# Start-up of a fused LayerNorm, linear-recurrence and FFN kernel: per-token-block transposes and first projection, reordered scalar and vector prologue, and a changed weight-keeping schedule

A Trainium2 kernel in raw Bass for eight cores, reviewed for correctness before it was run.

## The reference

~~~python
import numpy as np
import jax
import jax.numpy as jnp
def _softmax(x, axis=-1):
    return jax.nn.softmax(x, axis=axis)
def _gelu(x):
    return jax.nn.gelu(x, approximate=True)
def _silu(x):
    return jax.nn.silu(x)
def _sigmoid(x):
    return jax.nn.sigmoid(x)
def _layernorm(x, axis=-1, eps=1e-5):
    m = jnp.mean(x, axis=axis, keepdims=True)
    v = jnp.var(x, axis=axis, keepdims=True)
    return (x - m) / jnp.sqrt(v + eps)
def _scatter_add(tgt, idx, src, axis=0):
    return tgt.at[idx].add(src)
def _segment_sum(src, seg, n):
    return jax.ops.segment_sum(src, seg, n)
kernel_name = 'mk_recurrent_d1_jaxref_1024_ae3cca'
def setup_inputs(seed: int = 0):
    np.random.seed(seed)
    _w = jnp.asarray
    def _L0_attn_setup():
        import jax, jax.numpy as jnp
        import numpy as np
        B_SZ, L, H, P = (4, 4096, 1024, 1024)
        R_MIN, R_MAX, MAX_PHASE = (0.0, 1.0, 6.28)
        key = jax.random.key(seed)
        ks = jax.random.split(key, 8)
        inputs = jax.random.normal(ks[0], (B_SZ, L, H), dtype=jnp.float32)
        u1 = jax.random.uniform(ks[1], (P,))
        nu = -0.5 * jnp.log(u1 * (R_MAX ** 2 - R_MIN ** 2) + R_MIN ** 2)
        nu_log = jnp.log(nu)
        u2 = jax.random.uniform(ks[2], (P,))
        theta_log = jnp.log(MAX_PHASE * u2)
        B_re = jax.random.normal(ks[3], (P, H)) * jnp.sqrt(0.5 / P)
        B_im = jax.random.normal(ks[4], (P, H)) * jnp.sqrt(0.5 / P)
        C_re = jax.random.normal(ks[5], (H, P)) * jnp.sqrt(1.0 / H)
        C_im = jax.random.normal(ks[6], (H, P)) * jnp.sqrt(1.0 / H)
        D = jax.random.normal(ks[7], (H,))
        diag_lambda = jnp.exp(-jnp.exp(nu_log) + 1j * jnp.exp(theta_log))
        gamma_log = jnp.log(jnp.sqrt(1.0 - jnp.abs(diag_lambda) ** 2))
        return {'inputs': inputs, 'nu_log': nu_log.astype(jnp.float32), 'theta_log': theta_log.astype(jnp.float32), 'B_re': B_re.astype(jnp.float32), 'B_im': B_im.astype(jnp.float32), 'C_re': C_re.astype(jnp.float32), 'C_im': C_im.astype(jnp.float32), 'D': D.astype(jnp.float32), 'gamma_log': gamma_log.astype(jnp.float32)}
    _L0_attn_in = _L0_attn_setup()
    def _L0_ffn_setup():
        import jax, jax.numpy as jnp
        import numpy as np
        HIDDEN = 1024
        INTER = 4096
        key = jax.random.key(seed)
        k1, k2, k3, k4, k5 = jax.random.split(key, 5)
        hidden_states = jax.random.normal(k1, (4, 2048, HIDDEN), dtype=jnp.float32)
        W1 = jax.random.normal(k2, (HIDDEN, INTER), dtype=jnp.float32) * (1.0 / np.sqrt(HIDDEN))
        b1 = jax.random.normal(k3, (INTER,), dtype=jnp.float32) * 0.02
        W2 = jax.random.normal(k4, (INTER, HIDDEN), dtype=jnp.float32) * (1.0 / np.sqrt(INTER))
        b2 = jax.random.normal(k5, (HIDDEN,), dtype=jnp.float32) * 0.02
        return {'hidden_states': hidden_states, 'W1': W1, 'b1': b1, 'W2': W2, 'b2': b2}
    _L0_ffn_in = _L0_ffn_setup()
    _d = {
        "L0_attn_inputs": _L0_attn_in["inputs"],
        "L0_attn_nu_log": _L0_attn_in["nu_log"],
        "L0_attn_theta_log": _L0_attn_in["theta_log"],
        "L0_attn_B_re": _L0_attn_in["B_re"],
        "L0_attn_B_im": _L0_attn_in["B_im"],
        "L0_attn_C_re": _L0_attn_in["C_re"],
        "L0_attn_C_im": _L0_attn_in["C_im"],
        "L0_attn_D": _L0_attn_in["D"],
        "L0_attn_gamma_log": _L0_attn_in["gamma_log"],
        "L0_ffn_W1": _L0_ffn_in["W1"],
        "L0_ffn_b1": _L0_ffn_in["b1"],
        "L0_ffn_W2": _L0_ffn_in["W2"],
        "L0_ffn_b2": _L0_ffn_in["b2"],
    }
    _x0 = _d["L0_attn_inputs"]
    _d["L0_attn_inputs"] = jax.random.normal(jax.random.fold_in(jax.random.key(seed), 1), (8, 8192, 1024), dtype=_x0.dtype)
    del _x0
    return _d
def reference(L0_attn_inputs, L0_attn_nu_log, L0_attn_theta_log, L0_attn_B_re, L0_attn_B_im, L0_attn_C_re, L0_attn_C_im, L0_attn_D, L0_attn_gamma_log, L0_ffn_W1, L0_ffn_b1, L0_ffn_W2, L0_ffn_b2):
    def _L0_attn_ref(inputs, nu_log, theta_log, B_re, B_im, C_re, C_im, D, gamma_log):
        import jax, jax.numpy as jnp
        import numpy as np
        B_SZ, L, H, P = (4, 4096, 1024, 1024)
        R_MIN, R_MAX, MAX_PHASE = (0.0, 1.0, 6.28)
        batch_size, input_length, _ = inputs.shape
        Lambda = jnp.exp(-jnp.exp(nu_log) + 1j * jnp.exp(theta_log))
        Bmat = B_re + 1j * B_im
        Cmat = C_re + 1j * C_im
        gamma = jnp.exp(gamma_log)
        B_norm = Bmat * gamma[:, None]
        def apply_step(elem_i, elem_j):
            a_i, bu_i = elem_i
            a_j, bu_j = elem_j
            return (a_j * a_i, a_j * bu_i + bu_j)
        Ls = jnp.broadcast_to(Lambda, (batch_size, input_length, Lambda.shape[0]))
        Bu = jnp.einsum('ph,blh->blp', B_norm, inputs.astype(B_norm.dtype))
        _, xs = jax.lax.associative_scan(apply_step, (Ls, Bu), axis=1)
        Cx = jnp.einsum('hp,blp->blh', Cmat, xs).real
        Du = D * inputs
        return Cx + Du
    def _L0_ffn_ref(hidden_states, W1, b1, W2, b2):
        import jax, jax.numpy as jnp
        import numpy as np
        HIDDEN = 1024
        INTER = 4096
        h = jax.nn.relu(jnp.einsum('bsh,hi->bsi', hidden_states, W1) + b1)
        return jnp.einsum('bsi,ih->bsh', h, W2) + b2
    x = L0_attn_inputs
    xn = _layernorm(x, axis=-1)
    s = _L0_attn_ref(xn, L0_attn_nu_log, L0_attn_theta_log, L0_attn_B_re, L0_attn_B_im, L0_attn_C_re, L0_attn_C_im, L0_attn_D, L0_attn_gamma_log)
    g = _silu(_L0_ffn_ref(xn, L0_ffn_W1, L0_ffn_b1, L0_ffn_W2, L0_ffn_b2))
    x = x + s * g
    return x
~~~

## The kernel before

This version passed the check below.

~~~python
import numpy as np
from contextlib import ExitStack
import concourse.bass as bass
import concourse.mybir as mybir
from concourse.bass_utils import run_bass_kernel_spmd
F32 = mybir.dt.float32
BF16 = mybir.dt.bfloat16
AF = mybir.ActivationFunctionType
ALU = mybir.AluOpType
H = 1024
I = 4096
T = 8192
N = 512
NSTEP = T // N
CH = H // 128
CI = I // 128
TB = N // 128
EPS = 1e-5
PI = float(np.pi)
TWO_PI = float(2 * np.pi)
RND_M = 12582912.0
ORDER = []
for _i in range(4):
    ORDER += [("B", _i), ("W1", 2 * _i), ("W1", 2 * _i + 1)]
ORDER += [("W2", _i) for _i in range(8)] + [("C", _i) for _i in range(4)]
NCH = len(ORDER)
PLACE = {c: i for i, c in enumerate(ORDER)}
RING = 6
KEEP_STEP = [4, 5, 5, 3, 4, 5, 5, 3, 4, 2, 5, 4, 1, 5, 3, 0, 4, 5, 2, 4, 3, 0, 5, 4]
LAST_KEEP = max(KEEP_STEP)
BY_DMA = LAST_KEEP + 1
def is_cast(n):
    return n // NCH <= KEEP_STEP[n % NCH]
def is_kept(n):
    return n // NCH == KEEP_STEP[n % NCH]
CASTS, LOADS, KEEPS = [], [], []
for _n in range(NCH * NSTEP):
    _mine = range(_n % RING, _n + 1, RING)
    CASTS.append(sum(is_cast(j) for j in _mine))
    LOADS.append(sum(not is_cast(j) for j in _mine))
    KEEPS.append(sum(is_kept(j) for j in _mine))
def build_program():
    nc = bass.Bass("TRN2", target_bir_lowering=False)
    x_d = nc.dram_tensor("x", [T, H], F32, kind="ExternalInput")
    w_d = nc.dram_tensor("w", [NCH, 128, 4096], F32, kind="ExternalInput")
    par_d = nc.dram_tensor("par", [128, 56], F32, kind="ExternalInput")
    dv_d = nc.dram_tensor("Dv", [H], F32, kind="ExternalInput")
    b2_d = nc.dram_tensor("b2", [H], F32, kind="ExternalInput")
    out_d = nc.dram_tensor("out", [T, H], F32, kind="ExternalOutput")
    wb_d = nc.dram_tensor("wb", [NCH, 128, 4096], BF16, kind="Internal")
    es = ExitStack()
    def sb(name, shape, dtype):
        return es.enter_context(nc.sbuf_tensor(name, shape, dtype))
    def sem(name):
        return es.enter_context(nc.semaphore(name))
    ring = [sb(f"ring{i}", [128, 4096], BF16) for i in range(RING)]
    cS = sb("cS", [128, CH * N], F32)
    sS = sb("sS", [128, CH * N], F32)
    pq = sb("pq", [128, 4 * N], F32)
    yy = sb("yy", [128, 2 * N], F32)
    xsr = sb("xsr", [128, CH * N], BF16)
    xsi = sb("xsi", [128, CH * N], BF16)
    h1 = sb("h1", [128, CI * N], BF16)
    xt = [sb(f"xt{i}", [128, TB * H], F32) for i in range(2)]
    xn = sb("xn", [128, TB * H], BF16)
    xT = sb("xT", [128, CH * N], BF16)
    gg = sb("gg", [128, TB * 512], F32)
    d_rep = sb("d_rep", [128, H], F32)
    b2_rep = sb("b2_rep", [128, H], F32)
    par = sb("par_s", [128, 56], F32)
    ab = sb("ab", [128, 64], F32)
    st = sb("st", [128, 48], F32)
    carry = sb("carry", [128, 2 * CH], F32)
    lad = sb("lad", [128, 10 * 16], F32)
    tiny8 = sb("tiny8", [128, 8], F32)
    tiny = sb("tiny", [128, 2], F32)
    lnp = sb("lnp", [128, 16], F32)
    gmv = sb("gmv", [128, 8], F32)
    ident = sb("ident", [128, 128], BF16)
    PS = es.enter_context(nc.psum_tensor("PS", [128, 4096], F32))
    def bk(b, n=1):
        return PS[:, b * 512:(b + n) * 512]
    d_par = sem("d_par")
    d_rows = sem("d_rows")
    d_x0 = [sem(f"d_x0_{i}") for i in range(TB)]
    d_x = [sem(f"d_x{i}") for i in range(2)]
    d_cast = [sem(f"d_cast{i}") for i in range(RING)]
    d_w = [sem(f"d_w{i}") for i in range(RING)]
    d_keep = [sem(f"d_keep{i}") for i in range(RING)]
    d_xT = sem("d_xT")
    d_out = sem("d_out")
    d_b0 = sem("d_b0")
    t_bu = sem("t_bu")
    t_w1 = sem("t_w1")
    t_w2c = sem("t_w2c")
    t_w2 = sem("t_w2")
    t_c = sem("t_c")
    t_xT = sem("t_xT")
    a_tab = sem("a_tab")
    a_vv = sem("a_vv")
    a_h1 = sem("a_h1")
    a_sqrt = sem("a_sqrt")
    a_norm = sem("a_norm")
    a_xT = sem("a_xT")
    a_g = sem("a_g")
    v_seq = sem("v_seq")
    v_tab = sem("v_tab")
    v_eps = sem("v_eps")
    v_ln = sem("v_ln")
    v_u = sem("v_u")
    v_xs = sem("v_xs")
    v_f = sem("v_f")
    v_c = sem("v_c")
    v_out = sem("v_out")
    p_id = sem("p_id")
    nu, th, gam, b1 = par[:, 0:8], par[:, 8:16], par[:, 16:24], par[:, 24:56]
    r_tab = ab[:, 0:8]
    gam_t = ab[:, 8:16]
    c512 = ab[:, 16:24]
    sdp = ab[:, 32:48]
    def x_rows(k, tb):
        return bass.AP(x_d.ap().tensor, (k * N + tb * 128) * H, [[H, 128], [1, H]])
    def x_landed(k):
        return d_x[k % 2], 16 * TB * ((k + 1) // 2)
    def out_rows(k, tb, first=0, last=H):
        return bass.AP(out_d.ap().tensor, (k * N + tb * 128) * H + first,
                       [[H, 128], [1, last - first]])
    def consumed(n):
        k, (kind, i) = n // NCH, ORDER[n % NCH]
        if kind == "B":
            return t_bu, 8 * k + 2 * i + 2
        if kind == "W1":
            return t_w1, 32 * k + 4 * i + 4
        if kind == "W2":
            if i % 4 < 3:
                return t_w2c, 6 * k + 3 * (i // 4) + i % 4 + 1
            return t_w2, 8 * k + 4 * (i // 4) + 4
        return t_c, 8 * k + 4 * (i // 2) + 4
    def landed(n):
        if is_cast(n):
            return d_cast[n % RING], 16 * CASTS[n]
        return d_w[n % RING], 16 * LOADS[n]
    def kept(n):
        return d_keep[n % RING], 16 * KEEPS[n]
    def first_kept(n):
        return KEEP_STEP[n % NCH] * NCH + n % NCH
    def sync_program(eng):
        def slot_free(n):
            eng.wait_ge(*consumed(n - RING))
            if is_kept(n - RING):
                eng.wait_ge(*kept(n - RING))
        def keep(n):
            eng.wait_ge(*landed(n))
            eng.dma_start(bass.AP(wb_d.ap().tensor, (n % NCH) * 128 * 4096,
                                  [[4096, 128], [1, 4096]]),
                          ring[n % RING][:, :]).then_inc(d_keep[n % RING], 16)
        for tb in range(TB):
            eng.dma_start(xt[0][:, tb * H:(tb + 1) * H], x_rows(0, tb)).then_inc(d_x0[tb], 16)
        for n in range(NCH * NSTEP):
            k, c = n // NCH, n % NCH
            if not is_cast(n):
                slot_free(n)
                eng.wait_ge(*kept(first_kept(n)))
                eng.dma_start(ring[n % RING][:, :],
                              bass.AP(wb_d.ap().tensor, c * 128 * 4096,
                                      [[4096, 128], [1, 4096]])).then_inc(d_w[n % RING], 16)
            if n >= RING - 1 and is_kept(n - RING + 1):
                keep(n - RING + 1)
            if c == 22 and BY_DMA <= k + 1 < NSTEP:
                eng.wait_ge(t_w1, 32 * (k + 1))
                for tb in range(TB):
                    eng.wait_ge(a_norm, TB * (k + 1) + tb + 1)
                    eng.dma_start_transpose(
                        bass.AP(xT, tb * 128, [[CH * N, 128], [N, CH], [1, 128]]),
                        xn[:, tb * H:(tb + 1) * H]).then_inc(d_xT, 16)
            if c in (6, 7) and k >= 1:
                for tb in (2 * c - 12, 2 * c - 11):
                    eng.wait_ge(v_out, 8 * (k - 1) + 4 + tb + 1)
                    eng.dma_start(out_rows(k - 1, tb), xt[(k - 1) % 2][:, tb * H:(tb + 1) * H]
                                  ).then_inc(d_out, 16)
            if c in (9, 11, 13, 15) and k + 1 < NSTEP:
                if k == 0:
                    eng.wait_ge(*consumed(n - RING))
                else:
                    eng.wait_ge(d_out, 16 * TB * k)
                tb = (c - 9) // 2
                eng.dma_start(xt[(k + 1) % 2][:, tb * H:(tb + 1) * H], x_rows(k + 1, tb)
                              ).then_inc(d_x[(k + 1) % 2], 16)
        k = NSTEP - 1
        for h in range(2):
            for tb in range(TB):
                eng.wait_ge(v_out, 8 * k + 4 * h + tb + 1)
                o = h * 512
                eng.dma_start(out_rows(k, tb, o, o + 512),
                              xt[k % 2][:, tb * H + o:tb * H + o + 512]).then_inc(d_out, 16)
        eng.wait_ge(d_rows, 32)
        eng.wait_ge(d_out, 16 * TB * (NSTEP + 1))
    def gpsimd_program(eng):
        eng.memset(pq[:, 0:128], 1.0).then_inc(p_id, 1)
        eng.wait_ge(p_id, 1)
        eng.affine_select(pq[:, 128:256], pq[:, 0:128], [[1, 128]], ALU.is_equal, 0.0,
                          base=0, channel_multiplier=-1).then_inc(p_id, 1)
        eng.wait_ge(d_x0[1], 16)
        for n in range((LAST_KEEP + 1) * NCH):
            if not is_cast(n):
                continue
            if n >= RING:
                eng.wait_ge(*consumed(n - RING))
                if is_kept(n - RING):
                    eng.wait_ge(*kept(n - RING))
            o = 0
            if n == 0:
                o = 2048
                eng.dma_start(ring[0][:, :o], bass.AP(w_d.ap().tensor, 0, [[4096, 128], [1, o]])
                              ).then_inc(d_b0, 16)
            eng.dma_start(ring[n % RING][:, o:],
                          bass.AP(w_d.ap().tensor, (n % NCH) * 128 * 4096 + o,
                                  [[4096, 128], [1, 4096 - o]])
                          ).then_inc(d_cast[n % RING], 16)
            if n == 12:
                for dst, src in ((d_rep, dv_d), (b2_rep, b2_d)):
                    eng.dma_start(dst[:, :], bass.AP(src.ap().tensor, 0, [[0, 128], [1, H]])
                                  ).then_inc(d_rows, 16)
    def tensor_program(eng):
        def chunk(k, kind, i):
            n = k * NCH + PLACE[(kind, i)]
            eng.wait_ge(*landed(n))
            return ring[n % RING]
        def transposes(k, c):
            b = c % 4 + (4 if k == 0 else 0)
            if c >= 4:
                eng.wait_ge(a_xT, 8 * k + c - 3)
            elif k >= 1:
                eng.wait_ge(v_c, 8 * (k - 1) + c + 1)
            for tb in range(TB):
                inst = eng.matmul(bk(b)[:, tb * 128:(tb + 1) * 128],
                                  xn[:, tb * H + c * 128:tb * H + (c + 1) * 128],
                                  ident[:, :], start=True, stop=True)
            inst.then_inc(t_xT, 1)
        def bu_first():
            eng.wait_ge(d_b0, 16)
            w = ring[0]
            for c in range(4):
                transposes(0, c)
            for kc in range(CH):
                eng.wait_ge(a_xT, kc + 1)
                for comp in range(2):
                    inst = eng.matmul(bk(comp), w[:, comp * 1024 + kc * 128:
                                                  comp * 1024 + kc * 128 + 128],
                                      xT[:, kc * N:(kc + 1) * N],
                                      start=(kc == 0), stop=(kc == CH - 1))
                if kc + 4 < CH:
                    transposes(0, kc + 4)
            inst.then_inc(t_bu, 1)
        def bu(k, i):
            w = chunk(k, "B", i)
            for mi in range(2):
                m = 2 * i + mi
                if k == 0 and m == 0:
                    continue
                if m >= 2:
                    eng.wait_ge(a_vv, 8 * k + m - 1)
                elif k >= 1:
                    eng.wait_ge(v_c, 8 * (k - 1) + 2 * m + 2)
                for comp in range(2):
                    for kc in range(CH):
                        o = mi * 2048 + comp * 1024 + kc * 128
                        inst = eng.matmul(bk(2 * (m % 2) + comp), w[:, o:o + 128],
                                          xT[:, kc * N:(kc + 1) * N],
                                          start=(kc == 0), stop=(kc == CH - 1))
                inst.then_inc(t_bu, 1)
        def w1(k, i):
            w = chunk(k, "W1", i)
            for ml in range(4):
                mi = 4 * i + ml
                if mi >= 4:
                    eng.wait_ge(a_h1, 32 * k + mi - 3)
                elif k >= 1:
                    eng.wait_ge(v_c, 8 * (k - 1) + 4 + mi + 1)
                for kc in range(CH):
                    o = ml * 1024 + kc * 128
                    inst = eng.matmul(bk(4 + mi % 4), w[:, o:o + 128],
                                      xT[:, kc * N:(kc + 1) * N],
                                      start=(kc == 0), stop=(kc == CH - 1))
                inst.then_inc(t_w1, 1)
        def w2(k, i):
            w = chunk(k, "W2", i)
            q = i % 4
            if i < 4:
                eng.wait_ge(a_h1, 32 * k + 8 * q + 8)
            for tb in range(TB):
                for kl in range(8):
                    o = (q * 8 + kl) * N + tb * 128
                    inst = eng.matmul(bk(i - q + tb), h1[:, o:o + 128], w[:, kl * 512:(kl + 1) * 512],
                                      start=(q == 0 and kl == 0), stop=(q == 3 and kl == 7),
                                      skip_group_check=True)
                if q == 3:
                    inst.then_inc(t_w2, 1)
            if q < 3:
                inst.then_inc(t_w2c, 1)
        def cx(k, h):
            w = [chunk(k, "C", 2 * h), chunk(k, "C", 2 * h + 1)]
            for tb in range(TB):
                eng.wait_ge(v_f, 8 * k + 4 * h + tb + 1)
                for comp, xs in ((0, xsr), (1, xsi)):
                    for pc in range(CH):
                        o = pc * N + tb * 128
                        inst = eng.matmul(bk(4 * h + tb), xs[:, o:o + 128],
                                          w[comp][:, pc * 512:(pc + 1) * 512],
                                          start=(comp == 0 and pc == 0),
                                          stop=(comp == 1 and pc == CH - 1))
                inst.then_inc(t_c, 1)
                if h == 1 and tb % 2 == 0 and k + 1 < BY_DMA:
                    eng.wait_ge(a_norm, TB * (k + 2))
                    for c in range(2 * tb, 2 * tb + 4):
                        transposes(k + 1, c)
        eng.wait_ge(v_tab, 1)
        eng.wait_ge(a_norm, TB)
        bu_first()
        for k in range(NSTEP):
            if k < BY_DMA:
                eng.wait_ge(a_xT, 8 * (k + 1))
            else:
                eng.wait_ge(d_xT, 16 * TB * (k + 1 - BY_DMA))
            for i in range(4):
                bu(k, i)
                w1(k, 2 * i)
                w1(k, 2 * i + 1)
            eng.wait_ge(a_vv, 8 * (k + 1))
            for i in range(8):
                w2(k, i)
            eng.wait_ge(v_xs, 8 * (k + 1))
            cx(k, 0)
            cx(k, 1)
    def scalar_program(eng):
        def ln_root(k):
            eng.wait_ge(v_eps, k + TB)
            eng.activation(lnp[:, 8 * (k % 2):8 * (k % 2) + 4], lnp[:, 8 * (k % 2):8 * (k % 2) + 4],
                           AF.Sqrt).then_inc(a_sqrt, 1)
        def norm(k):
            eng.wait_ge(v_ln, k + TB)
            eng.wait_ge(v_u, 8 * k)
            if k <= BY_DMA:
                eng.wait_ge(t_xT, 8 * k)
            else:
                eng.wait_ge(d_xT, 16 * TB * (k - BY_DMA))
            for tb in range(TB):
                o = 8 * (k % 2) + tb
                eng.activation(xn[:, tb * H:(tb + 1) * H], xt[k % 2][:, tb * H:(tb + 1) * H],
                               AF.Identity, scale=lnp[:, o:o + 1], bias=lnp[:, o + 4:o + 5]
                               ).then_inc(a_norm, 1)
        def first_root(tb):
            eng.wait_ge(v_eps, tb + 1)
            eng.activation(lnp[:, tb:tb + 1], lnp[:, tb:tb + 1], AF.Sqrt).then_inc(a_sqrt, 1)
        def first_norm(tb):
            eng.wait_ge(v_ln, tb + 1)
            eng.activation(xn[:, tb * H:(tb + 1) * H], xt[0][:, tb * H:(tb + 1) * H],
                           AF.Identity, scale=lnp[:, tb:tb + 1], bias=lnp[:, tb + 4:tb + 5]
                           ).then_inc(a_norm, 1)
        def evict_xT(k, c):
            eng.wait_ge(t_xT, 8 * k + c + 1)
            eng.activation(xT[:, c * N:(c + 1) * N], bk(c % 4 + (4 if k == 0 else 0)), AF.Identity).then_inc(a_xT, 1)
        def evict_vv(k, m):
            eng.wait_ge(t_bu, 8 * k + m + 1)
            if 8 * k + m >= 4:
                eng.wait_ge(v_u, 8 * k + m - 3)
            v = xn[:, (m % 4) * 2 * N:(m % 4 + 1) * 2 * N]
            eng.activation(v, bk(2 * (m % 2), 2), AF.Identity,
                           scale=gam_t[:, m:m + 1]).then_inc(a_vv, 1)
        def evict_h1(k, mi):
            eng.wait_ge(t_w1, 32 * k + mi + 1)
            eng.activation(h1[:, mi * N:(mi + 1) * N], bk(4 + mi % 4), AF.Relu,
                           bias=b1[:, mi:mi + 1]).then_inc(a_h1, 1)
        def gate(k, h):
            for tb in range(TB):
                eng.wait_ge(v_f, 8 * k + 4 * h + tb + 1)
                g = gg[:, tb * 512:(tb + 1) * 512]
                eng.activation(g, g, AF.Silu).then_inc(a_g, 1)
        eng.dma_start(par[:, :], par_d.ap()).then_inc(d_par, 16)
        eng.wait_ge(d_par, 16)
        eng.activation(nu, nu, AF.Exp).then_inc(a_tab, 1)
        eng.wait_ge(a_tab, 1)
        eng.activation(r_tab, nu, AF.Exp, scale=-1.0).then_inc(a_tab, 1)
        eng.activation(gam_t, gam, AF.Exp).then_inc(a_tab, 1)
        eng.activation(th, th, AF.Exp).then_inc(a_tab, 1)
        first_root(0)
        first_norm(0)
        first_root(1)
        first_root(2)
        first_norm(1)
        first_root(3)
        first_norm(2)
        first_norm(3)
        eng.wait_ge(v_tab, 3)
        eng.activation(lad[:, 8:16], ab[:, 48:56], AF.Sin).then_inc(a_tab, 1)
        eng.activation(lad[:, 0:8], ab[:, 56:64], AF.Sin).then_inc(a_tab, 1)
        for c in range(CH):
            evict_xT(0, c)
        for k in range(NSTEP):
            for i in range(4):
                evict_vv(k, 2 * i)
                evict_vv(k, 2 * i + 1)
                for ml in range(8):
                    evict_h1(k, 8 * i + ml)
            if k + 1 < NSTEP:
                ln_root(k + 1)
                norm(k + 1)
            gate(k, 0)
            gate(k, 1)
            if k + 1 < BY_DMA:
                for c in range(CH):
                    evict_xT(k + 1, c)
    def vector_program(eng):
        count = {}
        def mark(inst, sem_=v_seq):
            count[sem_.name] = count.get(sem_.name, 0) + 1
            inst.then_inc(sem_, 1)
            return sem_, count[sem_.name]
        def view(t, off, dims):
            return bass.AP(t, off, dims)
        def mv(tb):
            return gmv[:, 2 * tb:2 * tb + 2]
        def ln_stats(k):
            eng.wait_ge(*x_landed(k))
            for tb in range(TB):
                for j in range(2):
                    done = mark(eng.bn_stats(st[:, tb * 12 + 6 * j:tb * 12 + 6 * j + 6],
                                             xt[k % 2][:, tb * H + 512 * j:tb * H + 512 * j + 512]))
            o = 8 * (k % 2)
            eng.wait_ge(*done)
            for tb in range(TB):
                agg = mark(eng.bn_aggr(mv(tb), st[:, tb * 12:tb * 12 + 12]))
            eng.wait_ge(*agg)
            mark(eng.tensor_scalar(lnp[:, o:o + 4], view(gmv, 1, [[8, 128], [2, 4]]), EPS, None,
                                   ALU.add), v_eps)
        def ln_finish(k):
            o = 8 * (k % 2)
            eng.wait_ge(a_sqrt, k + TB)
            t = mark(eng.reciprocal(lnp[:, o:o + 4], lnp[:, o:o + 4]))
            eng.wait_ge(*t)
            mark(eng.scalar_tensor_tensor(lnp[:, o + 4:o + 8], view(gmv, 0, [[8, 128], [2, 4]]),
                                          -1.0, lnp[:, o:o + 4], ALU.mult, ALU.mult), v_ln)
        def first_stats(tb):
            eng.wait_ge(d_x0[tb], 16)
            for j in range(2):
                t = mark(eng.bn_stats(st[:, tb * 12 + 6 * j:tb * 12 + 6 * j + 6],
                                      xt[0][:, tb * H + 512 * j:tb * H + 512 * j + 512]))
            eng.wait_ge(*t)
            t = mark(eng.bn_aggr(mv(tb), st[:, tb * 12:tb * 12 + 12]))
            eng.wait_ge(*t)
            mark(eng.tensor_scalar(lnp[:, tb:tb + 1], gmv[:, 2 * tb + 1:2 * tb + 2], EPS, None,
                                   ALU.add), v_eps)
        def first_finish(tb):
            eng.wait_ge(a_sqrt, tb + 1)
            t = mark(eng.reciprocal(lnp[:, tb:tb + 1], lnp[:, tb:tb + 1]))
            eng.wait_ge(*t)
            mark(eng.scalar_tensor_tensor(lnp[:, tb + 4:tb + 5], gmv[:, 2 * tb:2 * tb + 1],
                                          -1.0, lnp[:, tb:tb + 1], ALU.mult, ALU.mult), v_ln)
        def angles():
            wrap = ab[:, 48:56]
            cw = ab[:, 56:64]
            rnd = tiny8[:, :]
            eng.wait_ge(a_tab, 4)
            t = mark(eng.tensor_scalar(rnd, th, 1.0 / TWO_PI, None, ALU.mult))
            eng.wait_ge(*t)
            t = mark(eng.tensor_scalar(rnd, rnd, RND_M, -RND_M, ALU.add, ALU.add))
            eng.wait_ge(*t)
            t = mark(eng.scalar_tensor_tensor(wrap, rnd, -TWO_PI, th, ALU.mult, ALU.add), v_tab)
            eng.wait_ge(*t)
            t = mark(eng.tensor_scalar(cw, wrap, PI / 2, None, ALU.add))
            eng.wait_ge(*t)
            t = mark(eng.tensor_scalar(rnd, cw, 1.0 / TWO_PI, None, ALU.mult))
            eng.wait_ge(*t)
            t = mark(eng.tensor_scalar(rnd, rnd, RND_M, -RND_M, ALU.add, ALU.add))
            eng.wait_ge(*t)
            mark(eng.scalar_tensor_tensor(cw, rnd, -TWO_PI, cw, ALU.mult, ALU.add), v_tab)
        def double(lv, first, rows):
            n = 1 << lv
            def seg(tab, at):
                return view(tab, first * N + at, [[CH * N, 128], [N, rows], [1, n]])
            def each(off):
                return view(lad, lv * 16 + off + first, [[160, 128], [1, rows], [0, n]])
            ta = view(pq, 0, [[4 * N, 128], [n, rows], [1, n]])
            tb_ = view(pq, 2 * N, [[4 * N, 128], [n, rows], [1, n]])
            mark(eng.tensor_tensor(ta, seg(sS, 0), each(8), ALU.mult))
            mark(eng.tensor_tensor(tb_, seg(cS, 0), each(8), ALU.mult))
            t = mark(eng.tensor_tensor(seg(cS, n), seg(cS, 0), each(0), ALU.mult))
            u = mark(eng.tensor_tensor(seg(sS, n), seg(sS, 0), each(0), ALU.mult))
            eng.wait_ge(*t)
            mark(eng.tensor_tensor(seg(cS, n), seg(cS, n), ta, ALU.subtract))
            eng.wait_ge(*u)
            t = mark(eng.tensor_tensor(seg(sS, n), seg(sS, n), tb_, ALU.add))
            eng.wait_ge(*t)
        def tables():
            mark(eng.memset(view(cS, 0, [[CH * N, 128], [N, CH]]), 1.0))
            t = mark(eng.memset(view(sS, 0, [[CH * N, 128], [N, CH]]), 0.0))
            mark(eng.memset(carry[:, :], 0.0))
            eng.wait_ge(a_tab, 6)
            for lv in range(9):
                c, s = lad[:, lv * 16:lv * 16 + 8], lad[:, lv * 16 + 8:lv * 16 + 16]
                o = lv * 16 + 16
                eng.wait_ge(*t)
                mark(eng.tensor_tensor(st[:, 0:8], c, c, ALU.mult))
                mark(eng.tensor_tensor(st[:, 8:16], s, s, ALU.mult))
                t = mark(eng.tensor_tensor(st[:, 16:24], c, s, ALU.mult))
                eng.wait_ge(*t)
                mark(eng.tensor_tensor(lad[:, o:o + 8], st[:, 0:8], st[:, 8:16], ALU.subtract))
                t = mark(eng.tensor_scalar(lad[:, o + 8:o + 16], st[:, 16:24], 2.0, None,
                                           ALU.mult))
            eng.wait_ge(*t)
            for lv in range(6):
                double(lv, 0, CH)
            mark(eng.tensor_copy(c512, lad[:, 144:152]))
            mark(eng.tensor_scalar(view(ab, 32, [[64, 128], [2, 8]]), lad[:, 152:160], -1.0, None,
                                   ALU.mult))
            mark(eng.tensor_copy(view(ab, 33, [[64, 128], [2, 8]]), lad[:, 152:160]))
        def tables_high(first):
            for lv in range(6, 9):
                double(lv, first, 4)
        P1, P2 = pq[:, 0:2 * N], pq[:, 2 * N:4 * N]
        def state(k, m):
            u = (m % 4) * 2 * N
            us = view(xn, u + N, [[TB * H, 128], [-N, 2], [1, N]])
            cc = view(cS, m * N, [[CH * N, 128], [0, 2], [1, N]])
            ss = view(sS, m * N, [[CH * N, 128], [0, 2], [1, N]])
            p1 = view(pq, 0, [[4 * N, 128], [N, 2], [1, N]])
            p2 = view(pq, 2 * N, [[4 * N, 128], [N, 2], [1, N]])
            y3 = view(yy, 0, [[2 * N, 128], [N, 2], [1, N]])
            ys = view(yy, N, [[2 * N, 128], [-N, 2], [1, N]])
            u3 = view(xn, u, [[TB * H, 128], [N, 2], [1, N]])
            eng.wait_ge(a_vv, 8 * k + m + 1)
            mark(eng.tensor_tensor(p1, u3, cc, ALU.mult))
            t = mark(eng.tensor_tensor(p2, us, ss, ALU.mult), v_u)
            eng.wait_ge(*t)
            tr = mark(eng.tensor_tensor(P1[:, 0:N], P1[:, 0:N], P2[:, 0:N], ALU.add))
            ti = mark(eng.tensor_tensor(P1[:, N:], P1[:, N:], P2[:, N:], ALU.subtract))
            for j, t in ((0, tr), (1, ti)):
                w = P1[:, j * N:(j + 1) * N]
                rb, wb = bass.broadcast_tensor_aps(r_tab[:, m:m + 1], w)
                eng.wait_ge(*t)
                y = mark(eng.tensor_tensor_scan(yy[:, j * N:(j + 1) * N], rb, wb,
                                                carry[:, 2 * m + j:2 * m + j + 1],
                                                ALU.mult, ALU.add))
            eng.wait_ge(*y)
            e = view(yy, N - 1, [[2 * N, 128], [N, 2]])
            e_s = view(yy, 2 * N - 1, [[2 * N, 128], [-N, 2]])
            t = mark(eng.tensor_tensor(tiny[:, :], e_s, sdp[:, 2 * m:2 * m + 2], ALU.mult))
            q = mark(eng.tensor_tensor(p1, y3, cc, ALU.mult))
            eng.wait_ge(*t)
            mark(eng.scalar_tensor_tensor(carry[:, 2 * m:2 * m + 2], e, c512[:, m:m + 1], tiny[:, :],
                                          ALU.mult, ALU.add))
            q = mark(eng.tensor_tensor(p2, ys, ss, ALU.mult))
            eng.wait_ge(*q)
            if m == 0 and k >= 1:
                eng.wait_ge(t_c, 8 * k)
            mark(eng.tensor_tensor(xsr[:, m * N:(m + 1) * N], P1[:, 0:N], P2[:, 0:N], ALU.subtract))
            t = mark(eng.scalar_tensor_tensor(xsi[:, m * N:(m + 1) * N], P1[:, N:], -1.0, P2[:, N:],
                                              ALU.mult, ALU.subtract), v_xs)
            eng.wait_ge(*t)
        def skip(k, h, tb):
            o = tb * H + h * 512
            p = 8 * (k % 2) + tb
            d = pq[:, tb * 512:(tb + 1) * 512]
            t = mark(eng.tensor_scalar(d, xt[k % 2][:, o:o + 512], lnp[:, p:p + 1],
                                       lnp[:, p + 4:p + 5], ALU.mult, ALU.add))
            eng.wait_ge(*t)
            t = mark(eng.tensor_tensor(d, d, d_rep[:, h * 512:(h + 1) * 512], ALU.mult))
            eng.wait_ge(*t)
        def gate_in(k, h, tb):
            eng.wait_ge(t_w2, 8 * k + 4 * h + tb + 1)
            mark(eng.tensor_tensor(gg[:, tb * 512:(tb + 1) * 512], bk(4 * h + tb),
                                   b2_rep[:, h * 512:(h + 1) * 512], ALU.add), v_f)
        def combine(k, h, tb):
            o = tb * H + h * 512
            x = xt[k % 2][:, o:o + 512]
            d = pq[:, tb * 512:(tb + 1) * 512]
            eng.wait_ge(t_c, 8 * k + 4 * h + tb + 1)
            t = mark(eng.tensor_tensor(d, d, bk(4 * h + tb), ALU.add), v_c)
            eng.wait_ge(*t)
            eng.wait_ge(a_g, 8 * k + 4 * h + tb + 1)
            t = mark(eng.tensor_tensor(d, d, gg[:, tb * 512:(tb + 1) * 512], ALU.mult))
            eng.wait_ge(*t)
            t = mark(eng.tensor_tensor(x, x, d, ALU.add), v_out)
            eng.wait_ge(*t)
        eng.wait_ge(p_id, 2)
        mark(eng.tensor_copy(ident[:, :], pq[:, 128:256]), v_tab)
        first_stats(0)
        first_finish(0)
        first_stats(1)
        first_stats(2)
        first_finish(1)
        first_stats(3)
        first_finish(2)
        first_finish(3)
        angles()
        tables()
        for k in range(NSTEP):
            for m in range(CH):
                if k == 0 and m % 4 == 0:
                    tables_high(m)
                state(k, m)
            if k + 1 < NSTEP:
                ln_stats(k + 1)
            if k == 0:
                eng.wait_ge(d_rows, 32)
            for tb in range(TB):
                skip(k, 0, tb)
            if k + 1 < NSTEP:
                ln_finish(k + 1)
            for tb in range(TB):
                gate_in(k, 0, tb)
            for tb in range(TB):
                combine(k, 0, tb)
                gate_in(k, 1, tb)
                skip(k, 1, tb)
            for tb in range(TB):
                combine(k, 1, tb)
    gpsimd_program(nc.gpsimd)
    sync_program(nc.sync)
    scalar_program(nc.scalar)
    vector_program(nc.vector)
    tensor_program(nc.tensor)
    es.close()
    return nc
_CACHED = {}
def lay_out(B_re, B_im, C_re, C_im, W1, W2):
    b = np.stack([B_re, B_im]).reshape(2, 4, 2, 128, 8, 128).transpose(1, 5, 2, 0, 4, 3)
    b = b.reshape(4, 128, 4096)
    w1 = W1.reshape(8, 128, 8, 4, 128).transpose(2, 1, 3, 0, 4).reshape(8, 128, 4096)
    w2 = W2.reshape(4, 8, 128, 2, 512).transpose(3, 0, 2, 1, 4).reshape(8, 128, 4096)
    c = np.stack([C_re, C_im]).reshape(2, 2, 512, 8, 128).transpose(1, 0, 4, 3, 2)
    c = c.reshape(4, 128, 4096)
    of = {"B": b, "W1": w1, "W2": w2, "C": c}
    return np.ascontiguousarray(np.stack([of[kind][i] for kind, i in ORDER]))
def kernel(L0_attn_inputs, L0_attn_nu_log, L0_attn_theta_log, L0_attn_B_re,
           L0_attn_B_im, L0_attn_C_re, L0_attn_C_im, L0_attn_D,
           L0_attn_gamma_log, L0_ffn_W1, L0_ffn_b1, L0_ffn_W2, L0_ffn_b2):
    def f32(a):
        return np.ascontiguousarray(np.asarray(a, dtype=np.float32))
    x = f32(L0_attn_inputs)
    columns = [f32(a).reshape(-1, 128).T for a in
               (L0_attn_nu_log, L0_attn_theta_log, L0_attn_gamma_log, L0_ffn_b1)]
    common = dict(
        w=lay_out(f32(L0_attn_B_re), f32(L0_attn_B_im), f32(L0_attn_C_re),
                  f32(L0_attn_C_im), f32(L0_ffn_W1), f32(L0_ffn_W2)),
        par=np.ascontiguousarray(np.concatenate(columns, axis=1)),
        Dv=f32(L0_attn_D),
        b2=f32(L0_ffn_b2),
    )
    if "nc" not in _CACHED:
        _CACHED["nc"] = build_program()
    nc = _CACHED["nc"]
    in_maps = [dict(x=np.ascontiguousarray(x[c]), **common) for c in range(8)]
    res = run_bass_kernel_spmd(nc, in_maps, core_ids=list(range(8)))
    return np.stack([np.asarray(res.results[c]["out"]) for c in range(8)],
                    axis=0)
~~~

## The change

The change shortens the time before the first steady step. Step 0 is pipelined by token block: each 128-token block is normalised, transposed into two PSUM banks, evicted into strided columns of `xT` and fed to its quarter of the first Bu product, while the next block is still being normalised. The square-root table and the PE are warmed early, the exponentials move behind the first normalisations, and the sines move behind `evict_vv(0, 0)`. Two weight chunks are written back to DRAM at steps 4 and 5 instead of step 0, which relieves the DMA queues at the start.

~~~diff
--- before.py
+++ after.py
@@ -25,9 +25,9 @@
 ORDER += [("W2", _i) for _i in range(8)] + [("C", _i) for _i in range(4)]
 NCH = len(ORDER)
 PLACE = {c: i for i, c in enumerate(ORDER)}
 RING = 6
-KEEP_STEP = [4, 5, 5, 3, 4, 5, 5, 3, 4, 2, 5, 4, 1, 5, 3, 0, 4, 5, 2, 4, 3, 0, 5, 4]
+KEEP_STEP = [4, 5, 5, 3, 4, 5, 5, 3, 4, 2, 5, 4, 1, 5, 3, 4, 4, 5, 2, 4, 3, 5, 5, 4]
 LAST_KEEP = max(KEEP_STEP)
 BY_DMA = LAST_KEEP + 1
 def is_cast(n):
     return n // NCH <= KEEP_STEP[n % NCH]
@@ -74,8 +74,9 @@
     lad = sb("lad", [128, 10 * 16], F32)
     tiny8 = sb("tiny8", [128, 8], F32)
     tiny = sb("tiny", [128, 2], F32)
     lnp = sb("lnp", [128, 16], F32)
+    warm = sb("warm", [128, 1], F32)
     gmv = sb("gmv", [128, 8], F32)
     ident = sb("ident", [128, 128], BF16)
     PS = es.enter_context(nc.psum_tensor("PS", [128, 4096], F32))
     def bk(b, n=1):
@@ -141,8 +142,10 @@
             return d_cast[n % RING], 16 * CASTS[n]
         return d_w[n % RING], 16 * LOADS[n]
     def kept(n):
         return d_keep[n % RING], 16 * KEEPS[n]
+    def transposed(k):
+        return TB + CH * k
     def first_kept(n):
         return KEEP_STEP[n % NCH] * NCH + n % NCH
     def sync_program(eng):
         def slot_free(n):
@@ -226,33 +229,38 @@
             n = k * NCH + PLACE[(kind, i)]
             eng.wait_ge(*landed(n))
             return ring[n % RING]
         def transposes(k, c):
-            b = c % 4 + (4 if k == 0 else 0)
             if c >= 4:
-                eng.wait_ge(a_xT, 8 * k + c - 3)
-            elif k >= 1:
+                eng.wait_ge(a_xT, transposed(k - 1) + c - 3)
+            else:
                 eng.wait_ge(v_c, 8 * (k - 1) + c + 1)
             for tb in range(TB):
-                inst = eng.matmul(bk(b)[:, tb * 128:(tb + 1) * 128],
+                inst = eng.matmul(bk(c % 4)[:, tb * 128:(tb + 1) * 128],
                                   xn[:, tb * H + c * 128:tb * H + (c + 1) * 128],
                                   ident[:, :], start=True, stop=True)
             inst.then_inc(t_xT, 1)
-        def bu_first():
-            eng.wait_ge(d_b0, 16)
+        def first_transposes(tb):
+            eng.wait_ge(a_norm, tb + 1)
+            if tb >= 2:
+                eng.wait_ge(a_xT, tb - 1)
+            for c in range(CH):
+                inst = eng.matmul(bk(4 + 2 * (tb % 2), 2)[:, c * 128:(c + 1) * 128],
+                                  xn[:, tb * H + c * 128:tb * H + (c + 1) * 128],
+                                  ident[:, :], start=True, stop=True)
+            inst.then_inc(t_xT, 1)
+        def first_bu(tb):
             w = ring[0]
-            for c in range(4):
-                transposes(0, c)
-            for kc in range(CH):
-                eng.wait_ge(a_xT, kc + 1)
-                for comp in range(2):
-                    inst = eng.matmul(bk(comp), w[:, comp * 1024 + kc * 128:
-                                                  comp * 1024 + kc * 128 + 128],
-                                      xT[:, kc * N:(kc + 1) * N],
-                                      start=(kc == 0), stop=(kc == CH - 1))
-                if kc + 4 < CH:
-                    transposes(0, kc + 4)
-            inst.then_inc(t_bu, 1)
+            eng.wait_ge(a_xT, tb + 1)
+            for comp in range(2):
+                for kc in range(CH):
+                    o = comp * 1024 + kc * 128
+                    inst = eng.matmul(bk(comp)[:, tb * 128:(tb + 1) * 128], w[:, o:o + 128],
+                                      xT[:, kc * N + tb * 128:kc * N + (tb + 1) * 128],
+                                      start=(kc == 0), stop=(kc == CH - 1),
+                                      skip_group_check=True)
+            if tb == TB - 1:
+                inst.then_inc(t_bu, 1)
         def bu(k, i):
             w = chunk(k, "B", i)
             for mi in range(2):
                 m = 2 * i + mi
@@ -314,13 +322,19 @@
                     eng.wait_ge(a_norm, TB * (k + 2))
                     for c in range(2 * tb, 2 * tb + 4):
                         transposes(k + 1, c)
         eng.wait_ge(v_tab, 1)
-        eng.wait_ge(a_norm, TB)
-        bu_first()
+        for _ in range(64):
+            eng.matmul(bk(3)[:, 0:128], ident[:, :], ident[:, :], start=True, stop=True)
+        first_transposes(0)
+        eng.wait_ge(d_b0, 16)
+        for tb in range(TB):
+            if tb + 1 < TB:
+                first_transposes(tb + 1)
+            first_bu(tb)
         for k in range(NSTEP):
             if k < BY_DMA:
-                eng.wait_ge(a_xT, 8 * (k + 1))
+                eng.wait_ge(a_xT, transposed(k))
             else:
                 eng.wait_ge(d_xT, 16 * TB * (k + 1 - BY_DMA))
             for i in range(4):
                 bu(k, i)
@@ -340,9 +354,9 @@
         def norm(k):
             eng.wait_ge(v_ln, k + TB)
             eng.wait_ge(v_u, 8 * k)
             if k <= BY_DMA:
-                eng.wait_ge(t_xT, 8 * k)
+                eng.wait_ge(t_xT, transposed(k - 1))
             else:
                 eng.wait_ge(d_xT, 16 * TB * (k - BY_DMA))
             for tb in range(TB):
                 o = 8 * (k % 2) + tb
@@ -356,11 +370,15 @@
             eng.wait_ge(v_ln, tb + 1)
             eng.activation(xn[:, tb * H:(tb + 1) * H], xt[0][:, tb * H:(tb + 1) * H],
                            AF.Identity, scale=lnp[:, tb:tb + 1], bias=lnp[:, tb + 4:tb + 5]
                            ).then_inc(a_norm, 1)
+        def first_xT(tb):
+            eng.wait_ge(t_xT, tb + 1)
+            eng.activation(bass.AP(xT, tb * 128, [[CH * N, 128], [N, CH], [1, 128]]),
+                           bk(4 + 2 * (tb % 2), 2), AF.Identity).then_inc(a_xT, 1)
         def evict_xT(k, c):
-            eng.wait_ge(t_xT, 8 * k + c + 1)
-            eng.activation(xT[:, c * N:(c + 1) * N], bk(c % 4 + (4 if k == 0 else 0)), AF.Identity).then_inc(a_xT, 1)
+            eng.wait_ge(t_xT, transposed(k - 1) + c + 1)
+            eng.activation(xT[:, c * N:(c + 1) * N], bk(c % 4), AF.Identity).then_inc(a_xT, 1)
         def evict_vv(k, m):
             eng.wait_ge(t_bu, 8 * k + m + 1)
             if 8 * k + m >= 4:
                 eng.wait_ge(v_u, 8 * k + m - 3)
@@ -376,30 +394,36 @@
                 eng.wait_ge(v_f, 8 * k + 4 * h + tb + 1)
                 g = gg[:, tb * 512:(tb + 1) * 512]
                 eng.activation(g, g, AF.Silu).then_inc(a_g, 1)
         eng.dma_start(par[:, :], par_d.ap()).then_inc(d_par, 16)
+        eng.wait_ge(p_id, 1)
+        eng.activation(warm[:, :], pq[:, 0:1], AF.Sqrt)
+        first_root(0)
+        first_norm(0)
+        first_root(1)
+        first_norm(1)
+        first_xT(0)
+        first_root(2)
+        first_norm(2)
+        first_xT(1)
+        first_root(3)
+        first_norm(3)
+        first_xT(2)
+        first_xT(3)
         eng.wait_ge(d_par, 16)
         eng.activation(nu, nu, AF.Exp).then_inc(a_tab, 1)
         eng.wait_ge(a_tab, 1)
         eng.activation(r_tab, nu, AF.Exp, scale=-1.0).then_inc(a_tab, 1)
         eng.activation(gam_t, gam, AF.Exp).then_inc(a_tab, 1)
         eng.activation(th, th, AF.Exp).then_inc(a_tab, 1)
-        first_root(0)
-        first_norm(0)
-        first_root(1)
-        first_root(2)
-        first_norm(1)
-        first_root(3)
-        first_norm(2)
-        first_norm(3)
-        eng.wait_ge(v_tab, 3)
-        eng.activation(lad[:, 8:16], ab[:, 48:56], AF.Sin).then_inc(a_tab, 1)
-        eng.activation(lad[:, 0:8], ab[:, 56:64], AF.Sin).then_inc(a_tab, 1)
-        for c in range(CH):
-            evict_xT(0, c)
+        eng.wait_ge(a_tab, 4)
         for k in range(NSTEP):
             for i in range(4):
                 evict_vv(k, 2 * i)
+                if k == 0 and i == 0:
+                    eng.wait_ge(v_tab, 3)
+                    eng.activation(lad[:, 8:16], ab[:, 48:56], AF.Sin).then_inc(a_tab, 1)
+                    eng.activation(lad[:, 0:8], ab[:, 56:64], AF.Sin).then_inc(a_tab, 1)
                 evict_vv(k, 2 * i + 1)
                 for ml in range(8):
                     evict_h1(k, 8 * i + ml)
             if k + 1 < NSTEP:
@@ -584,10 +608,10 @@
             eng.wait_ge(*t)
         eng.wait_ge(p_id, 2)
         mark(eng.tensor_copy(ident[:, :], pq[:, 128:256]), v_tab)
         first_stats(0)
+        first_stats(1)
         first_finish(0)
-        first_stats(1)
         first_stats(2)
         first_finish(1)
         first_stats(3)
         first_finish(2)
~~~

## The check

The check is the build for the chip, then a run in the instruction-level simulator with its race detector on. The run must end, and the outputs must be finite and agree with the reference within bounds. The ways it can end:

A. it passes
B. a data race: two accesses to the same memory (SBUF, PSUM or DRAM) that nothing orders, a PSUM bank conflict among them
C. a semaphore race: a wait that different increments can meet, or an increment or clear that is not ordered with a wait and can change what the wait sees
D. deadlock or hang: instructions wait on each other for ever, whether the build finds the cycle, the simulator stops, or the run times out
E. NaN or inf turns up in an output or on the way
F. wrong values: finite, but they differ from the reference by more than the check allows
G. a read of memory that was never written or still holds another tile's data, or an access out of bounds
H. the build refuses the kernel: no space, an operand or instruction that the hardware rules do not allow, or a check of the builder such as low-precision accumulation
I. the chip stops the program with an error

## The review, before the run

**Transpose counters.** Step 0 now adds 4 to `t_xT` and `a_xT`, and later steps add 8, so `transposed(k) = 4 + 8k`.
- `evict_xT(1, c)` waits for `t_xT` ≥ 5+c.
- `transposes(1, c)` with c ≥ 4 waits for `a_xT` ≥ 4+c-3, which is the eviction of c-4 from the same bank.
- `norm(6)` waits for 44, and the total is 4 + 5·8 = 44.
- No old `8 * k` count is left on these semaphores.

**PSUM in step 0.**
- `first_transposes` alternates banks 4,5 and 6,7. For tb ≥ 2 it waits `a_xT >= tb - 1`, so blocks 2 and 3 follow the evictions of blocks 0 and 1.
- `first_bu` writes banks 0 and 1. Each group runs kc 0 to 7 to its end before the next opens. A later `start` clears only written bits, not finished columns, as the Trainium skill's PSUM page says.
- `t_bu` rises only after block 3, so `evict_vv(0,0)` reads complete banks.
- Warm-up matmuls use bank 3, which nobody reads before bu m=1 restarts it on the same engine.
- W1 takes banks 4–7 only after `wait_ge(a_xT, transposed(0))`, that is 4.

**xT and xn.** `first_xT(tb)` writes columns c·512 + tb·128 to +128. `first_bu(tb)` reads exactly those after `a_xT >= tb + 1`. `first_xT(1)` may overlap `first_bu(0)`, but the bytes are disjoint. The existing DMA transposes already write the same interleaved pattern without waits between them. `evict_vv(0,0)` overwrites `xn` after `t_bu` ≥ 1, which follows every first transpose on the PE.

**Deadlock.**
- Vector runs stats0, stats1, finish0, stats2, finish1, stats3, finish2, finish3. Scalar runs root and norm in block order, with evictions after norm1, norm2 and norm3. Each finish waits for a root whose stats are already issued.
- PE runs T0, T1, B0, T2, B1, T3, B2, B3. T3 needs `a_xT` ≥ 2 and `a_norm` ≥ 4, both earlier on scalar than `first_xT(2)`. `d_b0` depends only on x block 1.
- `angles` needs `a_tab` 4, and the sines need `v_tab` 3. `tables` needs `a_tab` 6, which besides `v_tab` 3 needs `evict_vv(0,0)` and the PE first. There is no cycle.

**Scalar operands.** `gam_t` is the third `a_tab` increment and is covered by the new `wait_ge(a_tab, 4)`. `b1` follows `d_par`. `warm` reads `pq[:, 0:1]` after `p_id` 1. The next write of that column is in `double`, after `a_tab` ≥ 6, which comes from later instructions of the same in-order engine.

**Keep schedule.** Chunks 3, 9, 15 and 21 share slot 3; the keeps are now n=57, 75, 111 and 141, still distinct and ordered. Keep 141 is issued at sync trip 146, before load 147 reuses the slot. Load 135 waits for keep 111. `CASTS`, `LOADS` and `KEEPS` are recomputed from the table. `LAST_KEEP` stays 5, so the gpsimd range and `BY_DMA` do not move. The sync wait on `norm(6)` at trip 142 needs no later weight.

**Space.** The sum is about 210,668 bytes per partition against about 212,800 usable, with `warm` included.

**Numerics.** The same bf16 products are summed over the same kc order, and the sine inputs are unchanged.

**Least trusted place.** `first_xT` passes `activation` an output shaped [128, 8, 128] and an input shaped [128, 1024]. Element counts and order agree, so the engine's stream is right. No earlier compute instruction here mixes such shapes; only the DMA transpose does. A strict shape check would refuse it. A race detector that tracks only bounding ranges could also complain about the interleaved columns of `xT`.

Chances: A 0.78, B 0.05, C 0.01, D 0.03, E 0.01, F 0.03, G 0.01, H 0.07, I 0.01.

Forecast: A

## The result

The version passed the check. It also gave the right result on a Trainium2 chip.

## Which parts matter

Each of these was run through the same check:

- the change without its part at lines 240 to 322 (from `def bu_first():`) of the kernel before: was refused by the build ("ValueError: I-8324: sem-ge-imm wait on semaphore #149 (v_c) compares with -7, which the hardware reads as unsigned 4294967289. A wait value must be between 0 and 2147483647. /   line 666, in kernel: res = run_bass_kernel_spmd(nc, in_maps, core_ids=list(range(8)))")
- the change without its part at lines 380 to 398 (from `eng.wait_ge(d_par, 16)`) of the kernel before: was refused by the build ("ValueError: I-1528: sem-ge-imm wait on semaphore #134 (t_xT) compares with -3, which the hardware reads as unsigned 4294967293. A wait value must be between 0 and 2147483647. /   line 676, in kernel: res = run_bass_kernel_spmd(nc, in_maps, core_ids=list(range(8)))")

## Why

The version passed the simulator check and gave the right result on a chip. The orderings below come from the code. The two runs with a part left out show only that the new helpers and their callers must change together.

**Counts that start at 4.** Step 0 adds 4 to `t_xT` and to `a_xT`, one per token block. Each of steps 1 to 5 adds 8. `return TB + CH * k` gives 4, 12, up to 44, and every wait on these semaphores outside the step 0 helpers uses it. `norm(6)` waits for 44, which is exactly the total the PE ever posts. A wait left at `8 * k` would ask for 48 there and never be met (not run).

**Helpers without a step 0 case.** `transposes` and `evict_xT` are now called only with `k + 1`.
- With the old `bu_first` still calling `transposes(0, c)`, the wait becomes 8·(0−1)+0+1 = −7. The build refused it on `v_c`.
- With the old scalar prologue still calling `evict_xT(0, c)`, `transposed(-1) + 0 + 1` is 4−8+1 = −3. The build refused it on `t_xT`.

**PSUM.**
- Blocks 0 and 2 use banks 4 and 5, and blocks 1 and 3 use banks 6 and 7. `eng.wait_ge(a_xT, tb - 1)` holds block 2 until block 0 is evicted, and block 3 until block 1 is. It repeats a wait the PE has already made: `first_bu(tb - 2)` stands before `first_transposes(tb)` in PE order and waits for the same count, so this order would hold without it (not run).
- `first_bu` puts four column groups in one bank. Each ends its eight `kc` matmuls before the next `start` in that bank. Two groups left open there would lose a partial sum, because `start` clears the bank's written bits.

**xT and xn.** `first_bu(tb)` waits `a_xT >= tb + 1` and reads only block tb's 128 columns in each chunk. Later evictions of step 0 touch other columns. `evict_vv(0, 0)` overwrites `xn` only after `t_bu` reaches 1, and the PE issues that after all step 0 transposes.

**gam_t.** Formerly `wait_ge(v_tab, 3)` stood before the first `evict_vv` and covered it, since `angles` waits for `a_tab` 4. That wait now comes after `evict_vv(0, 0)`, so `eng.wait_ge(a_tab, 4)` before the loop replaces it. Dropping the new wait would leave a scalar operand with no wait on its own engine's write (not run).

**Sines inside the loop.** In scalar code order, the four exponentials come first, then `evict_vv(0, 0)`, then the wait for `v_tab` 3. The vector engine's `angles` needs `a_tab` 4, already posted by then. `tables` needs `a_tab` 6, which the two sines post. `evict_vv(0, 0)` needs the PE, and the PE needs only `ident`, the norms, the evictions and `d_b0`. No wait points back.

**Weight keeping.** Chunk 15 is now kept at n = 111 and chunk 21 at n = 141, both in slot 3. Cast 117 refills that slot on gpsimd after `eng.wait_ge(*kept(n - RING))`. Load 147 refills it on sync after `slot_free`. `CASTS`, `LOADS` and `KEEPS` are rebuilt from the table.

The evidence does not settle whether start-up became faster. It also does not show what each new wait, the early `Sqrt` or the 64 warm-up matmuls contribute alone.

## On a chip

The chip run gave the right result, so for correctness little is left open beyond the runs made. By the Trainium skill's TensorE page the PE clock opens only after about 3.4 µs of activity, on a free-running window. Whether the 64 warm-up matmuls buy time is therefore a chip measurement, and none is shown.

## The review in hindsight

The forecast of A was right. The deciding steps were the recount of `t_xT` and `a_xT` from 4, closed by "the total is 4 + 5·8 = 44", and the walk through PE, scalar and vector order in the prologue. The two refused builds agree with it: the negative waits come from step 0 calls that the full change no longer makes.

The place named as least trusted, the [128, 8, 128] output against a [128, 1024] input in `first_xT`, was accepted by the build. The interleaved columns of `xT` drew no complaint from the race detector.

One step was thin. For the keep schedule the review says "Keep 141 is issued at sync trip 146, before load 147 reuses the slot", but issue order does not finish a DMA. What protects the slot is the wait on `kept` in `slot_free`. The review also left out cast 117, which refills the slot of keep 111 and is held by the matching wait in `gpsimd_program`.

## What to carry to other kernels

When a prologue changes how often it increments a semaphore that later steps share, recompute every later wait from the new start, and check that the last wait, where it needs every increment, equals the total posted. When a helper loses its first-step case, look for callers still passing step 0: here both left-over callers produced negative wait values, and the build refused them. When DMAs reuse a slot, look for the wait on the earlier DMA's completion semaphore, because the Trainium skill's DMA page says that issue order does not order two DMAs.
